# First-chunk adaLN prologue: separate row buffer and PSUM bank for the second half, with both halves transposed and split inside the key loop

A Trainium2 kernel in raw Bass, reviewed for correctness before it was run.

## The reference

~~~python
import numpy as np
import jax
import jax.numpy as jnp
def _softmax(x, axis=-1):
    return jax.nn.softmax(x, axis=axis)
def _gelu(x):
    return jax.nn.gelu(x, approximate=True)
def _silu(x):
    return jax.nn.silu(x)
def _sigmoid(x):
    return jax.nn.sigmoid(x)
def _layernorm(x, axis=-1, eps=1e-05):
    m = jnp.mean(x, axis=axis, keepdims=True)
    v = jnp.var(x, axis=axis, keepdims=True)
    return (x - m) / jnp.sqrt(v + eps)
def _scatter_add(tgt, idx, src, axis=0):
    return tgt.at[idx].add(src)
def _segment_sum(src, seg, n):
    return jax.ops.segment_sum(src, seg, n)
kernel_name = 'mk_pixart_seq_d2_seqx_r4_8d52cf'
def setup_inputs(seed: int=0):
    np.random.seed(seed)
    _w = jnp.asarray
    def _rec_inputs():
        import jax
        import jax.numpy as jnp
        _rk = jax.random.key(seed)
        x = -0.0003929 + 0.9999 * jax.random.normal(jax.random.fold_in(_rk, 1), (2, 1024, 256), jnp.float32)
        _lenS = 1024 - jax.random.randint(jax.random.fold_in(_rk, 7), (2,), 0, max(1, 1024 // 4) + 1, jnp.int32)
        _lenS2 = 154 - jax.random.randint(jax.random.fold_in(_rk, 8), (2,), 0, max(1, 154 // 4) + 1, jnp.int32)
        _ctx_1024P = jax.random.normal(jax.random.fold_in(_rk, 11), (2, 16, 256), jnp.float32)
        _ctx_1024c = jax.random.dirichlet(jax.random.fold_in(_rk, 511), 0.3 * jnp.ones((16,), jnp.float32), (2, 154))
        _ctx_1024t = jnp.einsum('bsk,bkd->bsd', _ctx_1024c, _ctx_1024P)
        _ctx_1024t = _ctx_1024t * jax.lax.rsqrt(jnp.mean(jnp.square(_ctx_1024t)) + 1e-12) * 0.953939
        ctx_1024 = -1.39393e-06 + 0.999914 * (_ctx_1024t + 0.3 * jax.random.normal(jax.random.fold_in(_rk, 611), (2, 154, 256), jnp.float32))
        cond_1024 = -0.00920427 + 1.00102 * jax.random.normal(jax.random.fold_in(_rk, 12), (2, 256), jnp.float32)
        return (x, ctx_1024, cond_1024)
    x, ctx_1024, cond_1024 = _rec_inputs()
    def _L0_xcond_setup():
        import jax, jax.numpy as jnp
        import numpy as np
        EPS = 1e-05
        def _ada_ln(x, c, W_ss, b_ss):
            mu = jnp.mean(x, axis=-1, keepdims=True)
            var = jnp.mean((x - mu) ** 2, axis=-1, keepdims=True)
            h = (x - mu) / jnp.sqrt(var + EPS)
            ss = jax.nn.silu(c) @ W_ss + b_ss
            scale, bias = jnp.split(ss, 2, axis=-1)
            return (1.0 + scale)[:, None, :] * h + bias[:, None, :]
        key = jax.random.key(seed)
        ks = jax.random.split(key, 12)
        B, Lq, Lkv, H = (8, 512, 128, 256)
        s = 0.02
        return {'x_q': jax.random.normal(ks[0], (B, Lq, H), jnp.float32), 'x_kv': jax.random.normal(ks[1], (B, Lkv, H), jnp.float32), 't_vec': jax.random.normal(ks[2], (B, H), jnp.float32), 'Wq': jax.random.normal(ks[3], (H, H), jnp.float32) * s, 'bq': jnp.zeros((H,), jnp.float32), 'Wkv': jax.random.normal(ks[4], (H, 2 * H), jnp.float32) * s, 'bkv': jnp.zeros((2 * H,), jnp.float32), 'Wp': jax.random.normal(ks[5], (H, H), jnp.float32) * s, 'bp': jnp.zeros((H,), jnp.float32), 'Wss_q': jax.random.normal(ks[6], (H, 2 * H), jnp.float32) * s, 'bss_q': jnp.zeros((2 * H,), jnp.float32), 'Wss_kv': jax.random.normal(ks[7], (H, 2 * H), jnp.float32) * s, 'bss_kv': jnp.zeros((2 * H,), jnp.float32)}
    _L0_xcond_all = _L0_xcond_setup()
    _L0_xcond_in = {k: v for k, v in _L0_xcond_all.items() if k in ('Wq', 'bq', 'Wkv', 'bkv', 'Wp', 'bp', 'Wss_q', 'bss_q', 'Wss_kv', 'bss_kv')}
    del _L0_xcond_all
    def _L1_xcond_setup():
        import jax, jax.numpy as jnp
        import numpy as np
        H = 256
        RH = 2 * H
        E = 3
        B, T, P = (8, 512, 64)
        LN_EPS = 1e-05
        def _layer_norm(x, gamma, beta):
            mu = jnp.mean(x, axis=-1, keepdims=True)
            var = jnp.mean(jnp.square(x - mu), axis=-1, keepdims=True)
            return (x - mu) * jax.lax.rsqrt(var + LN_EPS) * gamma + beta
        key = jax.random.key(seed)
        ks = jax.random.split(key, 24)
        s = lambda fan_in: 1.0 / np.sqrt(fan_in)
        inp = {'mix_hidden_states': jax.random.normal(ks[0], (B, T, H), jnp.float32), 'global_anchor': jax.random.normal(ks[1], (B, H), jnp.float32), 'prototype_bank': jax.random.normal(ks[2], (B, P, H), jnp.float32), 'ln_gamma': jnp.ones((H,), jnp.float32), 'ln_beta': jnp.zeros((H,), jnp.float32), 'Wq': jax.random.normal(ks[3], (H, H), jnp.float32) * s(H), 'Wk': jax.random.normal(ks[4], (H, H), jnp.float32) * s(H), 'Wv': jax.random.normal(ks[5], (H, H), jnp.float32) * s(H), 'router_W': jax.random.normal(ks[6], (3 * H, E), jnp.float32) * s(3 * H), 'router_b': jnp.zeros((E,), jnp.float32), 'e_w1': jax.random.normal(ks[7], (E, 3 * H, RH), jnp.float32) * s(3 * H), 'e_b1': jnp.zeros((E, RH), jnp.float32), 'e_w2': jax.random.normal(ks[8], (E, RH, H), jnp.float32) * s(RH), 'e_b2': jnp.zeros((E, H), jnp.float32), 'gate_w1': jax.random.normal(ks[9], (3 * H, H), jnp.float32) * s(3 * H), 'gate_b1': jnp.zeros((H,), jnp.float32), 'gate_w2': jax.random.normal(ks[10], (H, H), jnp.float32) * s(H), 'gate_b2': jnp.zeros((H,), jnp.float32), 'out_w': jax.random.normal(ks[11], (H, H), jnp.float32) * s(H), 'out_b': jnp.zeros((H,), jnp.float32)}
        return inp
    _L1_xcond_all = _L1_xcond_setup()
    _L1_xcond_in = {k: v for k, v in _L1_xcond_all.items() if k in ('ln_gamma', 'ln_beta', 'Wq', 'Wk', 'Wv', 'router_W', 'router_b', 'e_w1', 'e_b1', 'e_w2', 'e_b2', 'gate_w1', 'gate_b1', 'gate_w2', 'gate_b2', 'out_w', 'out_b')}
    del _L1_xcond_all
    return {'x': x, 'ctx_1024': ctx_1024, 'cond_1024': cond_1024, 'L0_xcond_Wq': _L0_xcond_in['Wq'], 'L0_xcond_bq': _L0_xcond_in['bq'], 'L0_xcond_Wkv': _L0_xcond_in['Wkv'], 'L0_xcond_bkv': _L0_xcond_in['bkv'], 'L0_xcond_Wp': _L0_xcond_in['Wp'], 'L0_xcond_bp': _L0_xcond_in['bp'], 'L0_xcond_Wss_q': _L0_xcond_in['Wss_q'], 'L0_xcond_bss_q': _L0_xcond_in['bss_q'], 'L0_xcond_Wss_kv': _L0_xcond_in['Wss_kv'], 'L0_xcond_bss_kv': _L0_xcond_in['bss_kv'], 'L1_xcond_ln_gamma': _L1_xcond_in['ln_gamma'], 'L1_xcond_ln_beta': _L1_xcond_in['ln_beta'], 'L1_xcond_Wq': _L1_xcond_in['Wq'], 'L1_xcond_Wk': _L1_xcond_in['Wk'], 'L1_xcond_Wv': _L1_xcond_in['Wv'], 'L1_xcond_router_W': _L1_xcond_in['router_W'], 'L1_xcond_router_b': _L1_xcond_in['router_b'], 'L1_xcond_e_w1': _L1_xcond_in['e_w1'], 'L1_xcond_e_b1': _L1_xcond_in['e_b1'], 'L1_xcond_e_w2': _L1_xcond_in['e_w2'], 'L1_xcond_e_b2': _L1_xcond_in['e_b2'], 'L1_xcond_gate_w1': _L1_xcond_in['gate_w1'], 'L1_xcond_gate_b1': _L1_xcond_in['gate_b1'], 'L1_xcond_gate_w2': _L1_xcond_in['gate_w2'], 'L1_xcond_gate_b2': _L1_xcond_in['gate_b2'], 'L1_xcond_out_w': _L1_xcond_in['out_w'], 'L1_xcond_out_b': _L1_xcond_in['out_b']}
def reference(x, ctx_1024, cond_1024, L0_xcond_Wq, L0_xcond_bq, L0_xcond_Wkv, L0_xcond_bkv, L0_xcond_Wp, L0_xcond_bp, L0_xcond_Wss_q, L0_xcond_bss_q, L0_xcond_Wss_kv, L0_xcond_bss_kv, L1_xcond_ln_gamma, L1_xcond_ln_beta, L1_xcond_Wq, L1_xcond_Wk, L1_xcond_Wv, L1_xcond_router_W, L1_xcond_router_b, L1_xcond_e_w1, L1_xcond_e_b1, L1_xcond_e_w2, L1_xcond_e_b2, L1_xcond_gate_w1, L1_xcond_gate_b1, L1_xcond_gate_w2, L1_xcond_gate_b2, L1_xcond_out_w, L1_xcond_out_b):
    import jax
    import jax.numpy as jnp
    def _L0_xcond_ref(x_q, x_kv, t_vec, Wq, bq, Wkv, bkv, Wp, bp, Wss_q, bss_q, Wss_kv, bss_kv):
        import jax, jax.numpy as jnp
        import numpy as np
        EPS = 1e-05
        def _ada_ln(x, c, W_ss, b_ss):
            mu = jnp.mean(x, axis=-1, keepdims=True)
            var = jnp.mean((x - mu) ** 2, axis=-1, keepdims=True)
            h = (x - mu) / jnp.sqrt(var + EPS)
            ss = jax.nn.silu(c) @ W_ss + b_ss
            scale, bias = jnp.split(ss, 2, axis=-1)
            return (1.0 + scale)[:, None, :] * h + bias[:, None, :]
        B, Lq, H = x_q.shape
        Lkv = x_kv.shape[1]
        nh = 16
        dh = H // nh
        xq = _ada_ln(x_q, t_vec, Wss_q, bss_q)
        xkv = _ada_ln(x_kv, t_vec, Wss_kv, bss_kv)
        q = (xq @ Wq + bq).reshape(B, Lq, nh, dh)
        kv = (xkv @ Wkv + bkv).reshape(B, Lkv, 2, nh, dh)
        k = kv[:, :, 0]
        v = kv[:, :, 1]
        scores = jnp.einsum('bqhd,bkhd->bhqk', q, k) / jnp.sqrt(jnp.float32(dh))
        attn = jax.nn.softmax(scores, axis=-1)
        out = jnp.einsum('bhqk,bkhd->bqhd', attn, v).reshape(B, Lq, H)
        return x_q + (out @ Wp + bp)
    def _L1_xcond_ref(mix_hidden_states, global_anchor, prototype_bank, ln_gamma, ln_beta, Wq, Wk, Wv, router_W, router_b, e_w1, e_b1, e_w2, e_b2, gate_w1, gate_b1, gate_w2, gate_b2, out_w, out_b):
        import jax, jax.numpy as jnp
        import numpy as np
        H = 256
        RH = 2 * H
        E = 3
        B, T, P = (8, 512, 64)
        LN_EPS = 1e-05
        def _layer_norm(x, gamma, beta):
            mu = jnp.mean(x, axis=-1, keepdims=True)
            var = jnp.mean(jnp.square(x - mu), axis=-1, keepdims=True)
            return (x - mu) * jax.lax.rsqrt(var + LN_EPS) * gamma + beta
        x = mix_hidden_states
        nx = _layer_norm(x, ln_gamma, ln_beta)
        q = nx @ Wq
        k = prototype_bank @ Wk
        v = prototype_bank @ Wv
        scores = jnp.einsum('bth,bph->btp', q, k) * H ** (-0.5)
        weights = jax.nn.softmax(scores, axis=-1)
        evidence = jnp.einsum('btp,bph->bth', weights, v)
        anchor = jnp.broadcast_to(global_anchor[:, None, :], nx.shape)
        combined = jnp.concatenate([nx, evidence, anchor], axis=-1)
        router_logits = combined @ router_W + router_b
        router_probs = jax.nn.softmax(router_logits, axis=-1)
        h = jax.nn.silu(jnp.einsum('btc,ecr->bter', combined, e_w1) + e_b1)
        expert_out = jnp.einsum('bter,erh->bteh', h, e_w2) + e_b2
        routed = jnp.sum(expert_out * router_probs[..., None], axis=-2)
        g = jax.nn.sigmoid(jax.nn.silu(combined @ gate_w1 + gate_b1) @ gate_w2 + gate_b2)
        refined_delta = g * (routed @ out_w + out_b)
        return x + refined_delta
    x = _L0_xcond_ref(x, ctx_1024, cond_1024, L0_xcond_Wq, L0_xcond_bq, L0_xcond_Wkv, L0_xcond_bkv, L0_xcond_Wp, L0_xcond_bp, L0_xcond_Wss_q, L0_xcond_bss_q, L0_xcond_Wss_kv, L0_xcond_bss_kv)
    x = _L1_xcond_ref(x, cond_1024, ctx_1024, L1_xcond_ln_gamma, L1_xcond_ln_beta, L1_xcond_Wq, L1_xcond_Wk, L1_xcond_Wv, L1_xcond_router_W, L1_xcond_router_b, L1_xcond_e_w1, L1_xcond_e_b1, L1_xcond_e_w2, L1_xcond_e_b2, L1_xcond_gate_w1, L1_xcond_gate_b1, L1_xcond_gate_w2, L1_xcond_gate_b2, L1_xcond_out_w, L1_xcond_out_b)
    return x
_drawn_inputs = setup_inputs
def setup_inputs(seed=0):
    import zlib
    import numpy as np
    out = dict(_drawn_inputs(seed))
    spreads = {'L0_xcond_bq': (0.0, 2.0),
     'L0_xcond_bkv': (0.0, 0.1),
     'L0_xcond_bp': (0.0, 0.1),
     'L0_xcond_bss_q': (0.0, 2.0),
     'L0_xcond_bss_kv': (0.0, 0.65),
     'L1_xcond_ln_gamma': (1.0, 0.588),
     'L1_xcond_ln_beta': (0.0, 0.607),
     'L1_xcond_router_b': (0.0, 0.413),
     'L1_xcond_e_b1': (0.0, 0.419),
     'L1_xcond_e_b2': (0.0, 0.1),
     'L1_xcond_gate_b1': (0.0, 0.8),
     'L1_xcond_gate_b2': (0.0, 0.8),
     'L1_xcond_out_b': (0.0, 0.1)}
    factors = {'L0_xcond_Wq': 8.0, 'L0_xcond_Wss_q': 8.0}
    for name, (base, spread) in spreads.items():
        noise = np.random.default_rng([zlib.crc32(name.encode()), seed]).standard_normal(out[name].shape)
        drawn = base * np.exp(spread * noise) if base else spread * noise
        out[name] = jnp.asarray(drawn.astype(out[name].dtype))
    for name, factor in factors.items():
        out[name] = (out[name] * factor).astype(out[name].dtype)
    return out
~~~

## The kernel before

This version passed the check below.

Parts that the change does not touch are left out, as marked.

~~~python
from contextlib import ExitStack
import numpy as np
import concourse.bass as bass
from concourse import mybir
F32 = mybir.dt.float32
F32R = mybir.dt.float32r
I32 = mybir.dt.int32
ALU = mybir.AluOpType
ACT = mybir.ActivationFunctionType
AXX = mybir.AxisListType.X
P = 128
B, LQ, D = 2, 1024, 256
LK = 154
NH, DH = 16, 16
KC = D // P
CT = 512
NC = B * LQ // CT
CPB = NC // B
TJ = CT // P
GH = 4
NG = NH // GH
NU = NG + 1
GR = NC * NG
KP = 160
KT = LK - P
E, RH = 3, 512
HB = E * RH // P
GB = D // P
# ... lines 29 to 31 left out
EPS = 1e-5
TAIL3 = 96
SM = {}
# ... lines 35 to 40 left out
SMW = _at
SHAPES = {
    "x": (P, B * LQ // P, D), "small": (P, SMW), "ident": (P, P), "ctx": (P, 3, D),
    "ctxT": (P, KC, B, KP), "wss": (P, KC, 8, P), "wq": (P, KC, NG, P), "wk": (P, KC, NG, P),
    "wv": (P, KC, D), "bv": (P, D), "wp": (P, KC, D), "bp": (P, D),
# ... lines 46 to 50 left out
def build(nc, dram, out):
    ctx = ExitStack()
    with ctx:
        def sem(name):
            return ctx.enter_context(nc.semaphore(name))
        def sb(name, shape, dt=F32, where=ctx):
            return where.enter_context(nc.sbuf_tensor(name, list(shape), dt))
        pair = ctx.enter_context(nc.psum_tensor("pair", [P, 2, 512], F32))
        bank = [ctx.enter_context(nc.psum_tensor(f"bank{i}", [P, 512], F32)) for i in range(6)]
        B_S, B_P, B_ST, B_U, B_TOK = [pair[:, i, :] for i in range(2)], bank[0:2], bank[2:4], bank[4], bank[5]
        B_Y, B_G, B_SC, B_H, B_F = B_S, bank[0], bank[1], bank[2:4], bank[4:6]
        SS_BANK = [B_U, B_P[1]]
        K_BANK = [B_ST[0], B_ST[1], B_P[0], B_P[1]]
        V_BANK = [B_U, B_TOK, B_ST[0], B_ST[1]]
        M_BANK = [B_TOK] * 4 + [(B_H[0], B_H[1], B_G)[n % 3] for n in range(8)]
        x = sb("x_sb", (P, NC * TJ, D))
        small = sb("small_sb", (P, SMW))
        ident = sb("ident_sb", (P, P))
        negI = sb("negI", (P, P), F32R)
        w1h = sb("w1h", (P, KC, W1N), F32R)
# ... lines 71 to 87 left out
        cr = sb("cr", (P, B, E))
        stage = [sb("stage0", (P, KC, 512)), sb("stage1", (P, KC, 256))]
        st6 = sb("st6", (P, TJ + 3, 6))
        mv = sb("mv", (P, TJ + 3, 2))
        rs = sb("rs", (P, 3, TJ + 3))
        def sm(name, i=0, n=1):
            return small[:, SM[name][0] + i:SM[name][0] + i + n]
        ops = ExitStack()
        ctxT = sb("ctxT_sb", (P, KC, B, KP), F32, ops)
# ... lines 97 to 110 left out
        KAW, KBW = GH * LK + P, GH * P + P
# ... lines 112 to 116 left out
        wql = sb("wql", (P, KC, NG, P), F32R, l0)
        ssc = sb("ssc", (P, 8, B), F32, l0)
        vmain = sb("vmain", (P, B, NH, 32), F32, l0)
        vtail = sb("vtail", (P, B, NG, P), F32, l0)
        lnt = sb("lnt", (P, 2, D), F32, l0)
        xh = sb("xh", (P, KC, CT), F32R, l0)
        xl = sb("xl", (P, KC, CT), F32R, l0)
        xf = sb("xf", (P, KC, CT), F32, l0)
        nm = sb("nm", (P, 2, TJ, P), F32R, l0)
        rz = sb("rz", (P, NH), F32, l0)
# ... lines 127 to 180 left out
        PE_PIECES = [("w1a", i) for i in range(4)] + [("ew2T", i) for i in range(3)]
# ... lines 182 to 188 left out
        prep_mm, prep_r, w1_r = sem("prep_mm"), sem("prep_ready"), sem("w1_split")
        ln_r, ln_t, xf_r, xh_r, xl_r = sem("ln_ready"), sem("ln_taken"), sem("xf_ready"), sem("xh_ready"), sem("xl_ready")
        pj_d, qh_r, ql_r = sem("proj_done"), sem("qh_ready"), sem("ql_ready")
        s1_d, mx_d, nm_d = sem("rowscores_done"), sem("max_done"), sem("shift_added")
# ... lines 193 to 204 left out
        OPS = [("pk", 0), ("v", 0), ("pk", 1), ("v", 1), ("kq", 0), ("b2", 0), ("kq", 1), ("b2", 1)]
        W2P = [[("w2", i, hf) for hf in range(2)] for i in range(3)]
        PREP = OPS + [("anchor", 0), ("mr", 0), ("anchor", 1), ("mr", 1), ("anchor", 2), ("cr",), ("anchor", 3),
                      *W2P[0], *W2P[1], *W2P[2]]
        PI = {t: n for n, t in enumerate(PREP)}
        def tile_steps(n):
            return ("uz", n), ("zt", n), ("wp", n)
        def l0_steps():
            yield from (("proj", 0, 0), ("proj", 0, 1))
# ... lines 214 to 220 left out
            for g in range(GR):
# ... lines 222 to 227 left out
                if c + 1 < NC:
# ... lines 229 to 231 left out
                    elif gi == 1:
                        fill[3] += (("rsqrt", c + 1),)
                        fill[5] += (("norm", c + 1, 0),)
                    elif gi == 2:
                        fill[0] += (("xt", c + 1, 0), ("norm", c + 1, 1))
                        fill[1] += (("xt", c + 1, 1), ("split", c + 1, 0))
                        fill[2] += (("split", c + 1, 1),)
                for at, place, i in ((GR - 4, 3, 0), (GR - 2, 0, 1), (GR - 2, 5, 2), (GR - 1, 0, 3), (GR - 1, 2, 4),
# ... lines 240 to 264 left out
        MP = [(0, i) for i in range(4)] + [(b, i) for i in range(4) for b in (None, 1)]
        MTAIL = MP.index((None, 3))
        NM0 = 4
        def m_hi(n):
            return n + 1 + sum(b is None for b, _ in MP[0:n + 1])
        def front1(c):
            n = TJ * c
# ... lines 272 to 307 left out
        def l1_steps():
            def products(c, m):
                yield ("part", c, m)
                if m % 4 == 2:
                    yield ("bias", c, m // 4)
                if m % 4 == 3:
                    for j in range(TJ):
                        yield ("sum", c, m // 4, j)
                        if (c, m) == (NC - 1, HB - 1):
                            yield ("final", TJ * c + j)
            for c in range(NC):
                take = front1(c + 1) if c + 1 < NC else iter(())
                for i, m in enumerate(HORD):
                    yield ("hidden", c, m)
                    if m < HB:
                        yield ("hsplit", c, m)
                    if i > GB + 1:
                        yield from products(c, HORD[i - 2])
                    elif i < 2 and c:
                        yield from products(c - 1, HB - 2 + i)
                    if c and 2 <= i < 2 + TJ:
                        yield ("final", TJ * (c - 1) + i - 2)
                    if c == 0 and i < E:
                        yield ("w2_split", i)
                    if 3 <= i < 3 + TJ:
                        yield ("gate", TJ * c + i - 3)
                    yield from next(take, ())
            yield from products(NC - 1, HB - 2)
            yield from products(NC - 1, HB - 1)
        LAST = TJ * (NC - 1)
        def tok_bank(n, step):
            return B_TOK if n < LAST else (B_TOK, B_U)[(3 * (n - LAST) + step) % 2]
        def feat(c):
            return [B_F[0][:, :], B_F[1][:, :]] if c else B_S
        HORD = [HB, HB + 1] + list(range(HB))
        def y_tile(j):
            return B_Y[j // 2][:, D * (j % 2):D * (j % 2) + D]
        def walk(steps, parts):
            for s in steps:
                if s[0] in parts:
                    parts[s[0]](*s[1:])
        block = ctx.enter_context(nc.Block())
        @block.sync
        def _(sp):
            def load(dst, name):
                sp.dma_start(dst, dram[name]).then_inc(ld[name], 16)
            load(small[:], "small")
            for half in (1, 0):
                sp.dma_start(wss[:, :, 4 * half:4 * half + 4, :], dram["wss"][:, :, 4 * half:4 * half + 4, :]).then_inc(ld_ss[half], 16)
                if half:
                    load(wk[:], "wk")
            load(wv[:], "wv")
            load(bv[:], "bv")
            load(wp[:], "wp")
            for c in range(1, NC):
                sp.dma_start(x[:, TJ * c:TJ * c + TJ, :], dram["x"][:, TJ * c:TJ * c + TJ, :]).then_inc(ld_x[c], 16)
            for n, (name, i) in enumerate(PE_PIECES):
                if n == 1:
                    sp.wait_ge(prep_r, len(OPS))
# ... lines 367 to 370 left out
                w = min(512, SHAPES[name][2] - 512 * i)
                sp.dma_start(stage[0][:, :, 0:w], dram[name][:, :, 512 * i:512 * i + w]).then_inc(ld_a[n], 16)
            sp.wait_ge(x1_r, TJ * NC)
            load(gw2[:], "gw2")
# ... lines 375 to 383 left out
        def _(pool):
            count = [0]
            def link(ins):
                count[0] += 1
                ins.then_inc(pch, 1)
                pool.wait_ge(pch, count[0])
            g_ = nc.gpsimd
            g_.memset(keys_[:].bitcast(F32), 0.0).then_inc(zeroed, 1)
# ... lines 392 to 394 left out
            g_.memset(vtail[:], 0.0).then_inc(zeroed, 1)
            pool.wait_ge(zeroed, 4)
            pool.wait_ge(ld["small"], 16)
            pool.wait_ge(ld["wq"], 16)
            g_.tensor_copy(wqh[:], wq[:]).then_inc(wq_r, 1)
            pool.wait_ge(wq_r, 1)
            g_.tensor_tensor(wql[:], wq[:], wqh[:], ALU.subtract).then_inc(wq_r, 1)
            pool.wait_ge(wq_r, 2)
            pool.wait_ge(kh_r, NG)
            for j in range(GH):
                r = slice(32 * j, 32 * j + 32)
                for dst, o, w in ((P * j, 0, P), (P * GH + 32 * j, P, KT)):
                    g_.tensor_scalar(kb[r, :, :, dst:dst + w].rearrange("p b g n -> p g b n"), kh[r, :, :, o:o + w],
                                     small[r, SM["m0"][0]:SM["m0"][1]], small[r, SM["m16"][0]:SM["m16"][1]],
                                     ALU.mult, ALU.add).then_inc(kb_r, 1)
                    pool.wait_ge(kb_r, 2 * j + (1 if w == P else 2))
            for j in range(GH):
                r = slice(32 * j, 32 * j + 32)
                link(g_.tensor_copy(vtail[r, :, :, 32 * j + DH:32 * j + DH + 1].rearrange("p b g o -> p (b g) o"),
                                    small[r, SM["m26"][0]:SM["m26"][1]].unsqueeze(1).broadcast_to([32, B * NG, 1])))
            g_.tensor_copy(kq[:, :, :, LK:SC1], sm("rwn", 0, KC * E).rearrange("p (k e) -> p k e", k=KC)
                           .unsqueeze(2).broadcast_to([P, KC, B, E])).then_inc(ones_r, 1)
            pool.wait_ge(ones_r, 1)
            def xb(c, half):
                if (c, half) == (0, 0):
                    pool.wait_ge(ld["bp"], 16)
                for j in (2 * half, 2 * half + 1):
                    n = TJ * c + j
                    pool.wait_ge(ln_r, n + 1)
                    g_.tensor_tensor(x[:, n, :], x[:, n, :], bp[:], ALU.add).then_inc(xb_r, 1)
            def newton(n):
                y, v, t = rs[:, 0, 0:TJ], rs[:, 1, 0:TJ], rs[:, 2, 0:TJ]
                pool.wait_ge(rg_r, n)
                for i in range(3):
                    link(g_.tensor_tensor(t, y, y, ALU.mult))
                    link(g_.tensor_tensor(t, t, v, ALU.mult))
                    link(g_.tensor_scalar(t, t, 1.5, None, ALU.subtract))
                    ins = g_.tensor_tensor(y, t, y, ALU.mult)
                    if i < 2:
                        link(ins)
                ins.then_inc(rs_r, 1)
            def piece(i):
                o = slice(256 * i, 256 * i + 256)
                pool.wait_ge(ld_b[i], 16)
                g_.tensor_copy(w1h[:, :, o], stage[1][:]).then_inc(w1_r, 1)
                pool.wait_ge(w1_r, 2 * i + 1)
                g_.tensor_tensor(w1l[:, :, o], stage[1][:], w1h[:, :, o], ALU.subtract).then_inc(w1_r, 1)
                if i + 1 < NW1:
                    pool.wait_ge(w1_r, 2 * i + 2)
                    pool.dma_start(stage[1][:], dram["w1n"][:, :, 256 * (i + 1):256 * (i + 2)]).then_inc(ld_b[i + 1], 16)
            def av(g):
                if g < NW1:
                    piece(g)
            pool.dma_start(stage[1][:], dram["w1n"][:, :, 0:256]).then_inc(ld_b[0], 16)
            xb(0, 0)
            xb(0, 1)
            walk(l0_steps(), {"xt": xb, "av": av, "rsqrt": newton, "ln_stats": lambda c: newton(NC + c)})
            pool.wait_ge(m_h, m_hi(MTAIL))
            for b in range(B):
                pool.dma_start(mt[64:96, b, :], mt[32 * b:32 * b + 32, b, :]).then_inc(mt_r, 16)
            def hsplit(c, m):
                q = HB * c + m
                pool.wait_ge(hh_r, q + 1)
                g_.tensor_tensor(hs[:, q % 3, 1, :], hid[:, q % 2, :], hs[:, q % 3, 0, :], ALU.subtract).then_inc(hl_r, 1)
            def final(n):
                pool.wait_ge(f_r, n + 1)
                g_.tensor_tensor(x[:, n, :], x[:, n, :], acc[:, n % TJ, :], ALU.add).then_inc(o_r, 1)
            walk(l1_steps(), {"hsplit": hsplit, "final": final, "ln_stats": lambda c: newton(NC + c)})
        @block.scalar
        def _(act):
            def load(dst, name):
                act.dma_start(dst, dram[name]).then_inc(ld[name], 16)
            load(ctxt[:], "ctx")
            act.dma_start(x[:, 0:TJ, :], dram["x"][:, 0:TJ, :]).then_inc(ld_x[0], 16)
            load(ident[:], "ident")
            load(wq[:], "wq")
            A = nc.scalar.activation
            act.wait_ge(ld["small"], 16)
            A(csilu[:], small[:, 0:KC * B].rearrange("p (k b) -> p k b", k=KC), ACT.Silu).then_inc(silu_d, 1)
            load(bp[:], "bp")
            load(ctxT[:], "ctxT")
            load(pw[:, 0], "pwqT")
            load(pw[:, 1], "pwk")
            load(pw[:, 2], "pwv")
            load(outw[:], "outw")
            load(outb[:], "outb")
            act.wait_ge(ss_r, 1)
            act.wait_ge(cl_t, 1)
            for k in range(KC):
                for b in range(B):
                    for dst, o, w in ((0, P * b, P), (P, B * P + 32 * b, 32)):
                        A(xkv[:, k, b, dst:dst + w], B_S[k][:, o:o + w], ACT.Identity, bias=ssc[:, 6 + k, b:b + 1],
                          scale=ssc[:, 4 + k, b:b + 1]).then_inc(xkv_r, 1)
            def xt(c, half):
                b = c // CPB
                act.wait_ge(ln_t, 2 * c + half + 1)
                if c:
                    act.wait_ge(xl_r, 2 * (c - 1) + half + 1)
                o = 2 * P * half
                for k in range(KC):
                    A(xf[:, k, o:o + 2 * P], B_TOK[:, 2 * P * k:2 * P * k + 2 * P], ACT.Identity, bias=ssc[:, 2 + k, b:b + 1],
                      scale=ssc[:, k, b:b + 1]).then_inc(xf_r, 1)
            act.wait_ge(bkm_r, 1)
            for gi in range(NG):
                act.wait_ge(k_mm, gi + 1)
                A(kg[:, gi], K_BANK[gi][:, 0:B * KP].rearrange("p (b n) -> p b n", b=B)[:, :, 0:LK], ACT.Identity,
                  bias=bkm[:, gi:gi + 1], scale=sm("m1")).then_inc(kg1_r, 1)
                A(kh[:, gi], K_BANK[gi][:, 0:B * KP].rearrange("p (b n) -> p b n", b=B), ACT.Identity,
                  bias=sm("bk", gi)).then_inc(kh_r, 1)
                if gi == 1:
                    act.wait_ge(ss_r, 2)
                    xt(0, 0)
            xt(0, 1)
            A(warm[:], sm("bq"), ACT.Exp)
            def proj(g, k):
                if k < KC - 1:
                    return
                act.wait_ge(pj_d, g + 1)
                if g >= 2:
                    act.wait_ge(st_d, (GH + 1) * (g - 1))
                A(qh[:, g % 2, :], B_P[g % 2][:, :], ACT.Identity, bias=sm("bq", g % NG)).then_inc(qh_r, 1)
            def keys(g, k):
                n = (GH + 1) * g + k
                act.wait_ge(st_d, n + 1)
                if k == 0 and g:
                    act.wait_ge(av_d, g)
                if n == 0:
                    act.wait_ge(v_r, 2 * B)
                A(pt[:, k, :], B_ST[n % 2][:, :], ACT.Exp, scale=DH ** -0.5).then_inc(ex_d, 1)
            def av(g):
                c = g // NG
                act.wait_ge(av_d, g + 1)
                if g == 0:
                    act.wait_ge(ka_r, B)
                if g >= NU:
                    act.wait_ge(uz_d, TJ * ((g - NU) // NG + 1))
                A(u[:, g % NU, :], B_U[:, :], ACT.Copy).then_inc(u_r, 1)
            def ztr(n):
                act.wait_ge(zt_d, n + 1)
# ... lines 534 to 547 left out
            def nxf_(c):
# ... lines 549 to 551 left out
                for k in range(KC):
                    if c:
                        act.wait_ge(nl_r, KC * (c - 1) + k + 1)
                    A(nxf[:, k, :], feat(c)[k], ACT.Identity, bias=sm("beta", k), scale=sm("gamma", k)).then_inc(nf_r, 1)
            def exp(n):
                act.wait_ge(nm1_r, n - n % 2 + 2)
                if n >= 2:
                    act.wait_ge(lg_r, n - 1)
                A(pe_[:, n % 2, :], B_SC[:, SC1 * (n % 2):SC1 * (n % 2) + LK], ACT.Exp, bias=nmx[:, n % 2:n % 2 + 1],
                  accum_out=sme[:, n % 2:n % 2 + 1]).then_inc(e1_d, 1)
            def wsplit(c):
# ... lines 563 to 572 left out
            def hidden(c, m):
# ... lines 574 to 579 left out
                else:
# ... lines 581 to 583 left out
                    dst = hid[:, q % 2, :]
                A(dst, B_H[n % 2][:, :], ACT.Silu, bias=ab1[:, m, c // CPB:c // CPB + 1]).then_inc(h_r, 1)
            def gate(n):
                act.wait_ge(gz_r, n + 1)
# ... lines 588 to 590 left out
            first = {"m_taken": mpiece, "nxf": nxf_, "exp": exp, "wsplit": wsplit, "router": router}
            walk(l0_steps(), {"xt": xt, "proj": proj, "keys": keys, "av": av, "zt": ztr, **first})
            walk(between_steps(), {"zt": ztr, **first})
            walk(l1_steps(), {"nxf": nxf_, "exp": exp, "wsplit": wsplit, "router": router, "hidden": hidden, "gate": gate})
        @block.vector
        def _(dve):
            V = nc.vector
# ... lines 598 to 605 left out
                    ins = V.bn_stats(st6[0:w, t, :], src)
                link(ins)
                for t, src in tiles:
                    w = src.shape[0]
                    ins = V.bn_aggr(mv[0:w, t, :], st6[0:w, t, :])
                link(ins)
            def guess(at=0, n=TJ):
                y, v, t = rs[:, 0, at:at + n], rs[:, 1, at:at + n], rs[:, 2, at:at + n]
                link(V.tensor_scalar(v, mv[:, at:at + n, 1], EPS, None, ALU.add))
                link(V.tensor_scalar(t.bitcast(I32), v.bitcast(I32), 1, None, ALU.logical_shift_right))
                V.tensor_scalar(y.bitcast(I32), t.bitcast(I32), -1.0, float(0x5F3759DF - 2 ** 31), ALU.mult, ALU.add)
                return V.tensor_scalar(v, v, 0.5, None, ALU.mult)
            def rsqrt(at, n):
                y, v, t = rs[:, 0, at:at + n], rs[:, 1, at:at + n], rs[:, 2, at:at + n]
                link(guess(at, n))
                for _ in range(3):
                    link(V.tensor_tensor(t, y, y, ALU.mult))
                    link(V.tensor_tensor(t, t, v, ALU.mult))
                    link(V.scalar_tensor_tensor(y, t, 1.5, y, ALU.subtract, ALU.mult))
            def normalised(dst, t, src, rows=P):
                return V.tensor_scalar(dst, src, mv[0:rows, t, 0:1], rs[0:rows, 0, t:t + 1], ALU.subtract, ALU.mult)
            def norm(c, half):
                if c and half == 0:
                    dve.wait_ge(rs_r, c)
                for j in (2 * half, 2 * half + 1):
                    n = TJ * c + j
                    if n >= 2:
                        dve.wait_ge(ln_t, 2 * c + half)
                    normalised(lnt[:, j % 2, :], j, x[:, n, :]).then_inc(ln_r, 1)
            def xsplit(c, half):
                o = slice(2 * P * half, 2 * P * half + 2 * P)
                dve.wait_ge(xf_r, KC * (2 * c + half + 1))
                if c:
                    dve.wait_ge(pj_d, NG * c)
                V.tensor_copy(xh[:, :, o], xf[:, :, o]).then_inc(xh_r, 1)
                dve.wait_ge(xh_r, 2 * c + half + 1)
                V.tensor_tensor(xl[:, :, o], xf[:, :, o], xh[:, :, o], ALU.subtract).then_inc(xl_r, 1)
            link(V.memset(mv[:], 1.0))
            dve.wait_ge(ld["ctx"], 16)
            stats([(TJ + t, ctxt[0:P if t < 2 else 64, t, :]) for t in range(3)])
            rsqrt(TJ, 3)
            for t in range(3):
                w = P if t < 2 else 64
                normalised(ctxt[0:w, t, :], TJ + t, ctxt[0:w, t, :], w).then_inc(cl_r, 1)
            def adaln(half):
                dve.wait_ge(ss_mm, 2 - half)
                for i in (4 * half, 4 * half + 2):
                    ins = V.scalar_tensor_tensor(ssc[:, i:i + 2, :], SS_BANK[half][:, B * i:B * (i + 2)].rearrange("p (m b) -> p m b", b=B),
                                                 1.0 if i % 4 == 0 else 0.0, sm("bss", i, 2).unsqueeze(2).broadcast_to([P, 2, B]),
                                                 ALU.add, ALU.add)
                ins.then_inc(ss_r, 1)
            dve.wait_ge(ld["small"], 16)
            V.tensor_scalar(bkm[:], sm("bk", 0, NG), sm("m1"), None, ALU.mult).then_inc(bkm_r, 1)
            adaln(1)
            dve.wait_ge(ld_x[0], 16)
            stats([(j, x[:, j, :]) for j in range(TJ)])
            rsqrt(0, TJ)
            norm(0, 0)
            adaln(0)
            dve.wait_ge(ld["ident"], 16)
            V.tensor_scalar(negI[:], ident[:], -1.0, None, ALU.mult).then_inc(neg_r, 1)
            dve.wait_ge(xkv_r, 2 * KC * B)
            for k in range(KC):
                ins = V.tensor_copy(xkv4[:, k, :, :, :], xkv[:, k, :, P:KP].unsqueeze(2).broadcast_to([P, B, GH, 32]))
            ins.then_inc(x4_r, 1)
            for gi in range(NG):
                dve.wait_ge(kh_r, gi + 1)
                dve.wait_ge(kg1_r, gi + 1)
                V.scalar_tensor_tensor(kg[:, gi], K_BANK[gi][:, 0:B * KP].rearrange("p (b n) -> p b n", b=B)[:, :, 0:LK],
                                       sm("bk", gi), kg[:, gi], ALU.add, ALU.subtract).then_inc(kg_r, 1)
                if gi == 1:
                    norm(0, 1)
                    xsplit(0, 0)
            xsplit(0, 1)
            dve.wait_ge(kg_r, NG)
            dve.wait_ge(zeroed, 1)
            def place(b):
                for j in range(GH):
                    r = slice(32 * j, 32 * j + 32)
                    for dst, o, w in ((LK * j, 0, LK), (LK * GH + 32 * j, P, KT)):
                        ins = V.tensor_copy(ka[r, b, :, dst:dst + w], kg[r, :, b, o:o + w])
                ins.then_inc(ka_r, 1)
            place(0)
            def val(n):
                b, tail = n % B, n // B
                src = V_BANK[n]
                if n == 0:
                    dve.wait_ge(ld["bv"], 16)
                    dve.wait_ge(zeroed, 4)
                dve.wait_ge(v_mm, n + 1)
                if not tail:
                    V.tensor_tensor(vmain[:, b, :, 0:DH], src[:, 0:D].rearrange("p (h d) -> p h d", h=NH),
                                    bv[:].rearrange("p (h d) -> p h d", h=NH), ALU.add).then_inc(v_r, 1)
                else:
                    link(V.tensor_tensor(vtf[:], src[:, 0:D], bv[:], ALU.add))
                    for j in range(GH):
                        r = slice(32 * j, 32 * j + 32)
                        ins = V.tensor_scalar(vtail[r, b, :, 32 * j:32 * j + DH],
                                              vtf[r, :].rearrange("p (g j d) -> p g j d", g=NG, j=GH)[:, :, j, :],
                                              small[r, SM["m26"][0]:SM["m26"][1]], None, ALU.mult)
# ... lines 706 to 739 left out
            def prep(n):
                t = PREP[n]
                dve.wait_ge(prep_mm, n + 1)
                src = B_TOK
                if t[0] == "anchor":
                    m0 = 4 * t[1]
# ... lines 746 to 787 left out
            def ln(c, half):
# ... lines 789 to 792 left out
                for j in (2 * half, 2 * half + 1):
                    n = TJ * c + j
                    if n >= 2:
                        dve.wait_ge(l_t, n - 1)
                    normalised(lnt1[:, n % 2, :], j, x[:, n, :]).then_inc(l_r, 1)
            def nxsplit(c):
                for k in range(KC):
# ... lines 800 to 860 left out
            def hsplit(c, m):
# ... lines 862 to 865 left out
                V.tensor_copy(hs[:, q % 3, 0, :], hid[:, q % 2, :]).then_inc(hh_r, 1)
            def bias(c, e):
                for j in range(TJ):
                    p_ = pr[:, c % 2, j, e:e + 1]
# ... lines 870 to 887 left out
            out_parts = {"uz": uz, "wp": wproj, "m_taken": mpiece}
            walk(l0_steps(), {"val": val, "place": place, "stats": chunk_stats, "rsqrt": chunk_rsqrt, "norm": norm, "split": xsplit, "rows": rows, "shift": shift, "prep": prep,
                              **out_parts, **front_parts})
            walk(between_steps(), {**out_parts, **front_parts})
            walk(l1_steps(), {"gate": gate, "w2_split": w2_split, "hsplit": hsplit, "bias": bias, "sum": expert_sum, "final": final, **front_parts})
        @block.tensor
        def _(pe):
            mm = nc.tensor.matmul
            def same(column):
                return column.broadcast_to([P, P])
            def passes(dst, terms, first=True, last=True, free=False):
                for i, (a, b_) in enumerate(terms):
                    ins = mm(dst, a, b_, start=first and i == 0, stop=last and i == len(terms) - 1,
                             skip_group_check=free)
                return ins
            def ss(half):
                for m in range(4 * half, 4 * half + 4):
                    ins = passes(SS_BANK[half][:, B * m:B * m + B], [(wss[:, k, m, :], csilu[:, k, :]) for k in range(KC)])
                ins.then_inc(ss_mm, 1)
            pe.wait_ge(ld_ss[1], 16)
            pe.wait_ge(silu_d, 1)
            ss(1)
            pe.wait_ge(ld["ident"], 16)
            for t in range(3):
                pe.wait_ge(cl_r, t + 1)
                w = P if t < 2 else 64
                for k in range(KC):
                    ins = nc.tensor.transpose(B_S[k][:, P * t:P * t + w], ctxt[0:w, t, P * k:P * k + P], ident[0:w, 0:w])
            ins.then_inc(cl_t, 1)
            tok = [None, None]
            def take_tok(freed, value):
                if tok[0] is not None:
                    pe.wait_ge(tok[0], tok[1])
                tok[0], tok[1] = freed, value
            def xt(c, half):
                take_tok(xf_r, KC * (2 * c + half + 1))
                for j in (2 * half, 2 * half + 1):
                    pe.wait_ge(ln_r, TJ * c + j + 1)
                    for k in range(KC):
                        ins = nc.tensor.transpose(B_TOK[:, 2 * P * k + P * (j % 2):2 * P * k + P * (j % 2) + P],
                                                  lnt[:, j % 2, P * k:P * k + P], ident[:])
                ins.then_inc(ln_t, 1)
            pe.wait_ge(ld_ss[0], 16)
            ss(0)
            pe.wait_ge(ld["wk"], 16)
            pe.wait_ge(xkv_r, 2 * KC * B)
            for g in range(NG):
                passes(K_BANK[g][:, 0:B * KP],
                       [(wk[:, k, g, :], xkv[:, k, :, :].rearrange("p b n -> p (b n)")) for k in range(KC)]).then_inc(k_mm, 1)
                if g == 1:
                    xt(0, 0)
            xt(0, 1)
            def val(n):
                b, tail = n % B, n // B
                if n == 0:
                    pe.wait_ge(ld["wv"], 16)
                    pe.wait_ge(x4_r, 1)
                    pe.wait_ge(ss_r, 2)
                elif n == 1:
                    take_tok(v_r, 2)
                else:
                    pe.wait_ge(kg_r, n - 1)
                passes(V_BANK[n][:, 0:D],
                       [((xkv4[:, k, b, :, :].rearrange("p a n -> p (a n)") if tail else xkv[:, k, b, 0:P]), wv[:, k, :])
                        for k in range(KC)]).then_inc(v_mm, 1)
            def proj(g, k):
                c, gi = divmod(g, NG)
                if g == 0:
                    pe.wait_ge(wq_r, 2)
                if g < 2:
                    pe.wait_ge(kg_r, g + 3)
                else:
                    pe.wait_ge(ql_r, g - 1)
                pe.wait_ge(xl_r, 2 * (c + 1))
                terms = [(wqh[:, k, gi, :], xh[:, k, :]), (wqh[:, k, gi, :], xl[:, k, :]), (wql[:, k, gi, :], xh[:, k, :])]
                ins = passes(B_P[g % 2][:, :], terms, first=k == 0, last=False, free=True)
                if k == KC - 1:
                    ins.then_inc(pj_d, 1)
            def rows(g, q):
# ... lines 967 to 973 left out
                for s in range(2):
                    ins = mm(B_S[s][:, 0:2 * LK], qh[:, g % 2, P * q:P * q + P],
                             ka[:, c // CPB, gi, 2 * LK * s:2 * LK * (s + 1)], start=True, stop=True)
                ins.then_inc(s1_d, 1)
# ... lines 978 to 1015 left out
            def uz(n):
                c, j = divmod(n, TJ)
                pe.wait_ge(u_r, NG * (c + 1))
                if n <= LAST:
                    take_tok(z_r, n + 1)
                dst = tok_bank(n, 0)
                for gi in range(NG):
                    ins = nc.tensor.transpose(dst[:, P * gi:P * gi + P], u[:, (NG * c + gi) % NU, P * j:P * j + P], ident[:])
                ins.then_inc(uz_d, 1)
            def ztr(n):
                if n < LAST:
                    take_tok(zt_r, n + 1)
                else:
                    pe.wait_ge(z_r, n + 1)
                    pe.wait_ge(x1_r, n)
                dst = tok_bank(n, 1)
                for k in range(KC):
                    ins = nc.tensor.transpose(dst[:, P * k:P * k + P], z[:, n % 2, P * k:P * k + P], ident[:])
                ins.then_inc(zt_d, 1)
            def wproj(n):
                if n == 0:
                    pe.wait_ge(ld["wp"], 16)
                if n < LAST:
                    take_tok(x1_r, n + 1)
                else:
                    pe.wait_ge(zt_r, n + 1)
                passes(tok_bank(n, 2)[:, 0:D], [(zt[:, n % 2, k, :], wp[:, k, :]) for k in range(KC)]).then_inc(wp_d, 1)
            def prep(n):
                t = PREP[n]
                if n:
                    pe.wait_ge(prep_r, n)
                take_tok(prep_r, n + 1)
                st, bk_ = stage[0], B_TOK
                if t[0] == "anchor":
                    i = t[1]
# ... lines 1051 to 1083 left out
            def mpiece(n):
# ... lines 1085 to 1089 left out
                if n < NM0:
                    take_tok(m_l, n + 1)
                if n == NM0:
                    pe.wait_ge(ex_d, (GH + 1) * GR)
# ... lines 1094 to 1097 left out
                src = M_BANK[n]
                rows_ = P if b is not None else 32 * B
                passes(src[0:rows_, 0:w],
                       [((vt[:, k].rearrange("p b n -> p (b n)") if b is None else vf[:, k, b, 0:P]),
                         w1e[:, k, 512 * i:512 * i + w]) for k in range(KC)]).then_inc(m_mm, 1)
            def nxt(c, half):
# ... lines 1104 to 1108 left out
                for j in (2 * half, 2 * half + 1):
                    n = TJ * c + j
                    pe.wait_ge(l_r, n + 1)
                    for k in range(KC):
                        ins = nc.tensor.transpose(feat(c)[k][:, P * j:P * j + P], lnt1[:, n % 2, P * k:P * k + P], ident[:])
                    ins.then_inc(l_t, 1)
            def score(n):
# ... lines 1116 to 1123 left out
            def wtr(n):
                c, j = divmod(n, TJ)
                pe.wait_ge(pn_r, n + 1)
                nc.tensor.transpose(feat(c)[0][:, P * j:P * j + P], pn[:, n % 2, :], ident[:])
                nc.tensor.transpose(feat(c)[1][0:TAIL3, P * j:P * j + P], pn3[:, n % 2].rearrange("p a n -> p (a n)"),
                                    ident[:]).then_inc(w_t, 1)
            def hidden(c, m):
                n = M1 * c + HORD.index(m)
# ... lines 1132 to 1171 left out
            front_parts = {"nxt": nxt, "score": score, "wtr": wtr}
            walk(l0_steps(), {"xt": xt, "val": val, "proj": proj, "rows": rows, "shift": shift, "keys": keys, "av": av, "prep": prep,
                              **rows_parts, **front_parts})
            walk(between_steps(), {**rows_parts, **front_parts})
            walk(l1_steps(), {"nxt": nxt, "score": score, "wtr": wtr, "hidden": hidden, "gate": gate, "part": part})
def laid_out(v):
# ... lines 1178 to 1190 left out
    a["small"] = np.concatenate([
# ... lines 1192 to 1196 left out
        chunks(rw[D:2 * D]).reshape(P, -1), chunks(f("L1_xcond_e_b2").T).reshape(P, -1)], axis=1)
    a["ident"] = np.eye(P, dtype=np.float32)
    ct = zeros(P, 3, D)
    for b in range(B):
# ... lines 1201 to 1216 left out
    a["gw2"], a["gb2"] = chunks(f("L1_xcond_gate_w2")), rep(f("L1_xcond_gate_b2"))
    return {n: np.ascontiguousarray(a[n].reshape(s)) for n, s in SHAPES.items()}
def kernel(**inputs):
    import concourse.bacc as bacc
# ... lines 1221 to 1223 left out
    dram = {n: nc.dram_tensor(f"in_{n}", s, F32, kind="ExternalInput").ap() for n, s in SHAPES.items()}
    out = nc.dram_tensor("out_x", SHAPES["x"], F32, kind="ExternalOutput").ap()
    build(nc, dram, out)
    r = run_bass_kernel_spmd(nc, [{f"in_{n}": a for n, a in arrays.items()}], core_ids=[0])
    return r.results[0]["out_x"].transpose(1, 0, 2).reshape(B, LQ, D)
~~~

## The change

In the prologue, the two halves of the first token chunk share one normalised-row buffer, `lnt`, and one transpose bank, `B_TOK`, so the second half waits for the first to drain. The change gives half 1 of chunk 0 its own storage: the still-unused weight staging buffer `stage[1]` and the score bank `B_S[0]`, which is idle once the context transposes have been read. Both halves are then normalised back to back, transposed, modulated and split during step 1 of the key loop. The first weight DMA into `stage[1]` is held until the transposes have read it, and later chunks keep the old buffers.

~~~diff
--- before.py
+++ after.py
@@ -336,8 +336,10 @@
             yield from products(NC - 1, HB - 1)
         LAST = TJ * (NC - 1)
         def tok_bank(n, step):
             return B_TOK if n < LAST else (B_TOK, B_U)[(3 * (n - LAST) + step) % 2]
+        def ln_rows(c, half):
+            return (stage[1], B_S[0]) if (c, half) == (0, 1) else (lnt, B_TOK)
         def feat(c):
             return [B_F[0][:, :], B_F[1][:, :]] if c else B_S
         HORD = [HB, HB + 1] + list(range(HB))
         def y_tile(j):
@@ -444,8 +446,9 @@
                     pool.dma_start(stage[1][:], dram["w1n"][:, :, 256 * (i + 1):256 * (i + 2)]).then_inc(ld_b[i + 1], 16)
             def av(g):
                 if g < NW1:
                     piece(g)
+            pool.wait_ge(ln_t, 2)
             pool.dma_start(stage[1][:], dram["w1n"][:, :, 0:256]).then_inc(ld_b[0], 16)
             xb(0, 0)
             xb(0, 1)
             walk(l0_steps(), {"xt": xb, "av": av, "rsqrt": newton, "ln_stats": lambda c: newton(NC + c)})
@@ -491,9 +494,9 @@
                 if c:
                     act.wait_ge(xl_r, 2 * (c - 1) + half + 1)
                 o = 2 * P * half
                 for k in range(KC):
-                    A(xf[:, k, o:o + 2 * P], B_TOK[:, 2 * P * k:2 * P * k + 2 * P], ACT.Identity, bias=ssc[:, 2 + k, b:b + 1],
+                    A(xf[:, k, o:o + 2 * P], ln_rows(c, half)[1][:, 2 * P * k:2 * P * k + 2 * P], ACT.Identity, bias=ssc[:, 2 + k, b:b + 1],
                       scale=ssc[:, k, b:b + 1]).then_inc(xf_r, 1)
             act.wait_ge(bkm_r, 1)
             for gi in range(NG):
                 act.wait_ge(k_mm, gi + 1)
@@ -503,9 +506,9 @@
                   bias=sm("bk", gi)).then_inc(kh_r, 1)
                 if gi == 1:
                     act.wait_ge(ss_r, 2)
                     xt(0, 0)
-            xt(0, 1)
+                    xt(0, 1)
             A(warm[:], sm("bq"), ACT.Exp)
             def proj(g, k):
                 if k < KC - 1:
                     return
@@ -628,11 +631,11 @@
                 if c and half == 0:
                     dve.wait_ge(rs_r, c)
                 for j in (2 * half, 2 * half + 1):
                     n = TJ * c + j
-                    if n >= 2:
+                    if c:
                         dve.wait_ge(ln_t, 2 * c + half)
-                    normalised(lnt[:, j % 2, :], j, x[:, n, :]).then_inc(ln_r, 1)
+                    normalised(ln_rows(c, half)[0][:, j % 2, :], j, x[:, n, :]).then_inc(ln_r, 1)
             def xsplit(c, half):
                 o = slice(2 * P * half, 2 * P * half + 2 * P)
                 dve.wait_ge(xf_r, KC * (2 * c + half + 1))
                 if c:
@@ -660,8 +663,9 @@
             dve.wait_ge(ld_x[0], 16)
             stats([(j, x[:, j, :]) for j in range(TJ)])
             rsqrt(0, TJ)
             norm(0, 0)
+            norm(0, 1)
             adaln(0)
             dve.wait_ge(ld["ident"], 16)
             V.tensor_scalar(negI[:], ident[:], -1.0, None, ALU.mult).then_inc(neg_r, 1)
             dve.wait_ge(xkv_r, 2 * KC * B)
@@ -673,11 +677,10 @@
                 dve.wait_ge(kg1_r, gi + 1)
                 V.scalar_tensor_tensor(kg[:, gi], K_BANK[gi][:, 0:B * KP].rearrange("p (b n) -> p b n", b=B)[:, :, 0:LK],
                                        sm("bk", gi), kg[:, gi], ALU.add, ALU.subtract).then_inc(kg_r, 1)
                 if gi == 1:
-                    norm(0, 1)
                     xsplit(0, 0)
-            xsplit(0, 1)
+                    xsplit(0, 1)
             dve.wait_ge(kg_r, NG)
             dve.wait_ge(zeroed, 1)
             def place(b):
                 for j in range(GH):
@@ -919,14 +922,16 @@
                 if tok[0] is not None:
                     pe.wait_ge(tok[0], tok[1])
                 tok[0], tok[1] = freed, value
             def xt(c, half):
-                take_tok(xf_r, KC * (2 * c + half + 1))
+                rows_, bank_ = ln_rows(c, half)
+                if (c, half) != (0, 1):
+                    take_tok(xf_r, KC * (2 * c + half + 1))
                 for j in (2 * half, 2 * half + 1):
                     pe.wait_ge(ln_r, TJ * c + j + 1)
                     for k in range(KC):
-                        ins = nc.tensor.transpose(B_TOK[:, 2 * P * k + P * (j % 2):2 * P * k + P * (j % 2) + P],
-                                                  lnt[:, j % 2, P * k:P * k + P], ident[:])
+                        ins = nc.tensor.transpose(bank_[:, 2 * P * k + P * (j % 2):2 * P * k + P * (j % 2) + P],
+                                                  rows_[:, j % 2, P * k:P * k + P], ident[:])
                 ins.then_inc(ln_t, 1)
             pe.wait_ge(ld_ss[0], 16)
             ss(0)
             pe.wait_ge(ld["wk"], 16)
@@ -935,9 +940,9 @@
                 passes(K_BANK[g][:, 0:B * KP],
                        [(wk[:, k, g, :], xkv[:, k, :, :].rearrange("p b n -> p (b n)")) for k in range(KC)]).then_inc(k_mm, 1)
                 if g == 1:
                     xt(0, 0)
-            xt(0, 1)
+                    xt(0, 1)
             def val(n):
                 b, tail = n % B, n // B
                 if n == 0:
                     pe.wait_ge(ld["wv"], 16)
~~~

## The check

The check is the build for the chip, then a run in the instruction-level simulator with its race detector on. The run must end, and the outputs must be finite and agree with the reference within bounds. The ways it can end:

A. it passes
B. a data race: two accesses to the same memory (SBUF, PSUM or DRAM) that nothing orders, a PSUM bank conflict among them
C. a semaphore race: a wait that different increments can meet, or an increment or clear that is not ordered with a wait and can change what the wait sees
D. deadlock or hang: instructions wait on each other for ever, whether the build finds the cycle, the simulator stops, or the run times out
E. NaN or inf turns up in an output or on the way
F. wrong values: finite, but they differ from the reference by more than the check allows
G. a read of memory that was never written or still holds another tile's data, or an access out of bounds
H. the build refuses the kernel: no space, an operand or instruction that the hardware rules do not allow, or a check of the builder such as low-precision accumulation
I. the chip stops the program with an error

## The review, before the run

**`stage[1]`, the riskiest reuse.** DVE writes it in `norm(0, 1)`. PE reads it in `xt(0, 1)` after `pe.wait_ge(ln_r, TJ * c + j + 1)`, which is 3 and then 4. Pool's first w1n DMA then overwrites it.
- The DMA now follows `pool.wait_ge(ln_t, 2)`. Only PE raises `ln_t`, by one per `xt`, so 2 means that both transposes have finished. DVE's write is ordered before that through `ln_r`.
- Later DMAs into the buffer come from `piece` on the same queue.
- The shape `(P, KC, 512→256)` in F32 gives two rows of 256 columns. `[:, j % 2, :]` and `P*k:P*k+P` fit exactly as they do in `lnt`.
- No earlier user of `stage[1]` is visible. The hidden prep lines could touch it, but prep runs after the prologue.

**`B_S[0]`, use before.** The context transposes fill it and ACT reads it into `xkv`. PE passes `pe.wait_ge(xkv_r, 2 * KC * B)` = 8 before the key loop, and ACT raises `xkv_r` 2·2·2 = 8 times. So every ACT read has ended before `xt(0, 1)` writes the bank.

**`B_S[0]`, use after.**
- ACT reads it after `ln_t` ≥ 2 and raises `xf_r` to 4.
- The next visible PE writer is `rows(0, ·)`, which comes after `proj(0, 0)` in PE order.
- `proj` waits `xl_r` ≥ 2. That needs DVE's `xsplit(0, 1)`, which waits `xf_r` ≥ 4. The chain closes without relying on the hidden waits of `rows`.
- Columns 0–127 and 256–383 (j=2), then 128–255 and 384–511 (j=3), cover what ACT reads.

**`B_TOK`.** `xt(0, 1)` skips `take_tok` and does not touch the bank. `tok` stays `(xf_r, 2)`, so `val(1)` waits for exactly the ACT reads of half 0. `xt(1, 0)` and later calls take the old path.

**`lnt`.** Dropping the wait for c=0 is safe because half 1 no longer writes `lnt`. `norm(1, 0)` waits `ln_t` ≥ 2 and `norm(1, 1)` waits `ln_t` ≥ 3, as before.

**Deadlock.**
- DVE runs `norm(0, 0)` and `norm(0, 1)` with no wait between them, then `adaln(0)`, which needs `ss_mm` = 2. PE runs `ss(0)` before the key loop.
- In step 1, PE needs `ln_r` = 4, which is already on its way. ACT needs `ss_r` = 2 and `ln_t` = 1, 2. DVE then needs `xf_r` = 2, 4.
- PE does not wait for `kg_r` before K matmuls 2 and 3, so no cycle forms.
- Pool already waits `kh_r` ≥ `NG`, and ACT reaches that only after its own `ln_t` ≥ 2 wait. The new Pool wait therefore blocks nothing further.

**Key banks.** ACT and DVE reach K banks 2 and 3 later, but `proj` still waits `kg_r` ≥ 3 and 4. `val(2)` and `val(3)` wait `kg_r` ≥ 1 and 2. DVE's `kg_r` follows ACT's `kh_r` and `kg1_r`.

**`x`, `mv`, `rs`.** Pool's in-place `xb` still waits `ln_r` ≥ n+1, raised by the DVE op that read that row. `rsqrt(0, TJ)` ends in a `link`, so the earlier `norm(0, 1)` reads finished statistics. The stats of chunk 1 come later on DVE.

**`xf`, `xh`, `xl`.** Half 1 writes columns 256–511, disjoint from half 0. Chunk 1 still waits `xl_r` and `pj_d`. `xl` reads `xh` only after `xh_r` ≥ 2.

**Engine rules and numerics.** The transposes remain fp32 into PSUM, which the Trainium skill's PSUM page lists among TensorE's allowed writes. ACT reads the bank only after the semaphore, so there is no bank collision. The arithmetic is unchanged.

The place that deserves the least trust is `stage[1]` as scratch, because some code that could name it is not shown. Next is the `B_S[0]` hand-over to `rows`, closed above through `xl_r`.

Chances: A 92%, B 3%, C 1%, D 1%, E 0.5%, F 1%, G 0.5%, H 1%, I 0%.

Forecast: A

## The result

The version passed the check.

## Which parts matter

Each of these was run through the same check:

- the change without its part at lines 448 to 495 (from `pool.dma_start(stage[1][:], dram["w1n"][:, :, 0:256]).then_inc(ld_b[0]`) of the kernel before: gave wrong values ("output 0 (2, 1024, 256): relative error 2.776e-02 (under 2e-2 is asked for); farthest at (0, 421, 241): -1.380845546722412 for -0.970660388469696")
- the change without its part at lines 507 to 634 (from `xt(0, 1)`) of the kernel before: produced NaN or inf ("NonfiniteError: pair has 32768 nan elements, 100%")

## Why

The change gives half 1 of chunk 0 a second row buffer, `stage[1]`, and a second transpose bank, `B_S[0]`. The four users of that pair must agree: DVE writes the rows, PE transposes them, ACT reads the bank, and Pool's DMA later takes the buffer back.

**Rows.** `norm(0, 1)` writes through `ln_rows(c, half)[0]`, and `xt(0, 1)` reads `rows_` after `pe.wait_ge(ln_r, TJ * c + j + 1)`, which is 3 and then 4. Both come from the same function, so they name the same buffer. The second left-out run split them. It put back the old `norm`, which writes `lnt`, and the old place of ACT's `xt(0, 1)`, while PE still read `stage[1]`. Nothing had written that buffer, because `pool.wait_ge(kh_r, NG)` still held back the first DMA. The run ended with "pair has 32768 nan elements, 100%". `B_S` is cut from `pair`, and 32768 is 128 partitions times 256 columns, the size of one ACT read in `xt`.

**Bank.** ACT reads `ln_rows(c, half)[1]`, the bank that PE filled. The first left-out run put back `B_TOK` there and also dropped Pool's wait. It gave a relative error of 2.776e-02, farthest at token 421. By the output's `transpose(1, 0, 2).reshape(B, LQ, D)`, token 421 is 3·128 + 37, so it lies in tile 3 and therefore in half 1 of chunk 0. That is where ACT would take rows from the wrong bank.

**Bank hand-over.** Before the key loop, PE passes `pe.wait_ge(xkv_r, 2 * KC * B)`, which is 8. ACT raises `xkv_r` eight times while it reads the context from `B_S`, so the bank is idle when `xt(0, 1)` writes it. Afterwards `proj(0, 0)` waits for `xl_r` at 2, DVE's `xsplit(0, 1)` waits for `xf_r` at 4, and ACT raises `xf_r` to 4 with its reads. `rows` writes `B_S` later in PE order.

**`B_TOK`.** `xt(0, 1)` skips `take_tok`, so the pending release stays at `xf_r` 2. That is exactly the two ACT reads of half 0, and `val(1)` waits for them.

**The DMA into `stage[1]`.** `pool.wait_ge(ln_t, 2)` orders it after both transposes. The printed code also orders it in another way. Pool has already passed `pool.wait_ge(kh_r, NG)`, and ACT raises `kh_r` to 3 and 4 only after its own wait for `ln_t` at 2 inside step 1. The explicit wait would not carry the order alone even if ACT's `xt(0, 1)` came after the loop again: ACT raises `kh_r` to 3 and 4 after `k_mm` 3 and 4, which PE raises after its own `xt(0, 1)`.

**Progress.** DVE now needs `xf_r` at 4 before the third key group. PE does not wait for `kg_r` inside the key loop, and ACT reaches `xt(0, 1)` after its waits for `k_mm` and `ln_t`, which PE raises, and for `ss_r` at 2. `adaln(0)` gives the last before DVE enters its loop. No cycle forms.

**What stays open.**
- Dropping Pool's wait alone was not run. By the chain above, the wrong values of the first run come from the bank and not from the DMA.
- In that run, the message reports values only. By the printed lines, `proj(0, 0)` comes first in PE's walk and waits for `xl_r` at 2, which DVE raises after `xf_r` at 4, so `val(1)` writes `B_TOK` after ACT's late reads. ACT then read half 0's rows a second time, but no dump of the bank is shown.
- Moving ACT's `xt(0, 1)` alone, or the `norm` target alone, was not run.

## On a chip

A simulator pass does not measure whether the earlier transposes save any time on the chip; nothing shown times them. The Trainium skill's PSUM page says that two engines on one bank and quadrant at once raise a collision error on hardware. Here the semaphore chains in the code keep PE and ACT apart on `B_S[0]`, but no chip run is shown.

## The review in hindsight

The forecast was right. The deciding step was closing `B_S[0]` at both ends with counted semaphores: `xkv_r` at 8 before the write, then `xf_r` at 4 to `xl_r` at 2 to `proj(0, 0)` before the next writer. The second was checking that `tok` stays at `(xf_r, 2)` when `take_tok` is skipped.

The review also saw that `pool.wait_ge(kh_r, NG)` already lies behind ACT's wait for `ln_t`, and concluded that the new Pool wait "blocks nothing further". It used this only against deadlock. The same chain also shows that the DMA into `stage[1]` would be ordered without the new line. It does not answer the review's reason for trusting `stage[1]` least, which was that some code that could name the buffer is not shown.

It checked that `stage[1]` has the shape of `lnt` and that the columns written cover those read. It did not spell out that DVE, PE and ACT must all switch together, which is what the two left-out runs break.

## What to carry to other kernels

When one trip of a loop is moved to its own buffer and bank, check that every engine picks the place by the same rule. A reader left on the old bank gave finite wrong values, and a writer left on the old buffer gave NaN in the simulator, which fills memory that was never written with NaN. For a borrowed PSUM bank, count the semaphores at both ends, from its last reader before to its next writer after, since the Trainium skill's PSUM page says that the hardware does not arbitrate between engines there.
